# Three-layer compressed interaction network with embedding gathers and a top MLP

A Trainium2 kernel in raw Bass, and a series of changes to it. Each change is traced through the code, then its result is given.

The batch runs as 16 steps in 4 blocks; block 0 and block 3 are unrolled, and blocks 1 and 2 are a `Fori` loop on every engine but Pool, which is fully unrolled. In each step DVE forms 20 pairs of field products in the ring `Z`, ACT rounds them into `Z_high`, Pool or DVE writes the remainder to `Z_low`, and PE multiplies both parts by split weights into `bank_x2`. Meanwhile ACT, PE and DVE compute the first layer of the next tile, and for the next block they stage, transpose and split four quarters of gathered rows into three bf16 parts in `parts`. Pool also issues the embedding gathers of blocks 2 and 3 into the two halves of `emb`. Counting semaphores such as `z_ready`, `z_high_ready`, `used`, `turned` and `gathered_later` order the engines.

## The inputs

The reference program's inputs, by name, type and shape:

~~~text
dense_ctx: float32 [512, 16]
ids: int32 [512, 39]
tbl_0: float32 [125000, 16]
tbl_1: float32 [12500, 16]
tbl_2: float32 [125000, 16]
tbl_3: float32 [125000, 16]
tbl_4: float32 [1250, 16]
tbl_5: float32 [125000, 16]
tbl_6: float32 [125000, 16]
tbl_7: float32 [12500, 16]
tbl_8: float32 [1250, 16]
tbl_9: float32 [125000, 16]
tbl_10: float32 [1000, 16]
tbl_11: float32 [1250, 16]
tbl_12: float32 [1250, 16]
tbl_13: float32 [1250, 16]
tbl_14: float32 [12500, 16]
tbl_15: float32 [12500, 16]
tbl_16: float32 [12500, 16]
tbl_17: float32 [1250, 16]
tbl_18: float32 [1000, 16]
tbl_19: float32 [12500, 16]
tbl_20: float32 [1000, 16]
tbl_21: float32 [1250, 16]
tbl_22: float32 [125000, 16]
tbl_23: float32 [125000, 16]
tbl_24: float32 [1000, 16]
tbl_25: float32 [1000, 16]
tbl_26: float32 [1000, 16]
tbl_27: float32 [12500, 16]
tbl_28: float32 [1000, 16]
tbl_29: float32 [12500, 16]
tbl_30: float32 [1250, 16]
tbl_31: float32 [1000, 16]
tbl_32: float32 [125000, 16]
tbl_33: float32 [1000, 16]
tbl_34: float32 [1250, 16]
tbl_35: float32 [12500, 16]
tbl_36: float32 [125000, 16]
tbl_37: float32 [1250, 16]
tbl_38: float32 [1000, 16]
W_top1: float32 [400, 512]
b_top1: float32 [512]
W_top2: float32 [512, 256]
b_top2: float32 [256]
W_top3: float32 [256, 1]
L0_rec_W0: float32 [128, 1521]
L0_rec_b0: float32 [128]
L0_rec_W1: float32 [128, 4992]
L0_rec_b1: float32 [128]
L0_rec_W2: float32 [128, 4992]
L0_rec_b2: float32 [128]
~~~

## The kernel

This version passes the check below.

~~~python
from contextlib import ExitStack
import numpy as np
import concourse.bass as bass
from concourse import mybir
F32 = mybir.dt.float32
F32R = mybir.dt.float32r
BF16 = mybir.dt.bfloat16
I32 = mybir.dt.int32
ALU = mybir.AluOpType
ACT = mybir.ActivationFunctionType
AX = mybir.AxisListType
BATCH, FIELDS, DIM, HID = 512, 39, 16, 128
P = 128
TILE = 512
ROWS = TILE // DIM
STEPS = BATCH // ROWS
BLOCKS = BATCH // P
PER_BLOCK = STEPS // BLOCKS
G_COLUMNS = FIELDS + 1
PARTS = 3
STACK = PARTS * FIELDS
L0_TILES = 7
J_GROUP, K_GROUP = 8, 16
A_GROUPS = -(-FIELDS // J_GROUP)
B_GROUPS = HID // K_GROUP
PAIRS = A_GROUPS * B_GROUPS // 2
A_PAIRS = B_GROUPS // 2
RING, RING_LOW = 5, 4
SUB = TILE // P
SUB_ROWS = P // DIM
QUART = DIM // 4
TOP1, TOP2 = 512, 256
L2_ROWS = P
LOW_LAG = 3
DMA_INC = 16
CONSTANTS = 7
SEL0, SELA = L0_TILES * STACK, A_GROUPS * P
SEL_COLUMNS = SEL0 + SELA + FIELDS
MEMBERS = L0_TILES * FIELDS
SQUARES = L0_TILES - 1
POOL_DOUBLES = [9, 12, 12, 14] + 2 * [13, 10, 13, 14] + [15, 17, 15, 15]
GATHERS = [0, 10, 10, 10, 9, 18, 7, 7, 7] + 7 * [0]
POOL_START = 6
PREPS = {1: [(0, 0), (1, 1)], 2: [(0, 2), (1, 3)]}
def takers(step):
    first = POOL_START if step == 0 else 0
    n, of = POOL_DOUBLES[step], PAIRS - first
    return ["dve"] * first + ["pool" if (i + 1) * n // of > i * n // of else "dve" for i in range(of)]
def build(nc, ids, tables, dense, w0a, w0b, w1, w2, wt1, wt2, wt3, bias, bt1, bt2, selections, mask, eye, out):
    ctx = ExitStack()
    with ctx:
        def sb(name, shape, dt=F32):
            return ctx.enter_context(nc.sbuf_tensor(name, shape, dt))
        def sem(name):
            return ctx.enter_context(nc.semaphore(name))
        idx = sb("idx", [P, BLOCKS, FIELDS], I32)
        emb = sb("emb", [P, 2, FIELDS * DIM])
        parts = sb("parts", [STACK, 2 * P * DIM], BF16)
        w1_high = sb("w1_high", [P, A_GROUPS * B_GROUPS, HID], F32R)
        w1_low = sb("w1_low", [P, A_GROUPS * B_GROUPS, HID], F32R)
        w0_high = sb("w0_high", [STACK, L0_TILES, HID], F32R)
        w0_low = sb("w0_low", [STACK, L0_TILES, HID], F32R)
        w2_sb = sb("w2_sb", [P, FIELDS, HID])
        Z = sb("Z", [P, RING, 2 * TILE])
        Z_high = sb("Z_high", [P, RING, 2 * TILE], F32R)
        Z_low = sb("Z_low", [P, RING_LOW, 2 * TILE], F32R)
        z0_odd = sb("z0_odd", [STACK, TILE])
        z0_high = sb("z0_high", [STACK, 2, TILE], F32R)
        z0_low = sb("z0_low", [STACK, 2, TILE], F32R)
        x1 = sb("x1", [P, TILE])
        x1_rep = sb("x1_rep", [P, B_GROUPS, TILE])
        x2 = sb("x2", [P, TILE])
        x2T = sb("x2T", [P, SUB, P])
        x0_diag = sb("x0_diag", [P, SUB, SUB_ROWS, G_COLUMNS])
        G = sb("G", [P, G_COLUMNS, L2_ROWS])
        res = sb("res", [P, 3, BATCH])
        prep_sb = sb("prep_sb", [P, P * QUART])
        stage = prep_sb[:, 0:QUART * PARTS * FIELDS].rearrange("p (d a f) -> p d a f", d=QUART, a=PARTS)
        rest = prep_sb[0:STACK, :].rearrange("p (b d) -> p b d", d=QUART)
        part_high = sb("part_high", [STACK, P, QUART], BF16)
        part_mid = sb("part_mid", [STACK, P, QUART], BF16)
        sel_sb = sb("sel_sb", [STACK, SEL_COLUMNS], BF16)
        sel0_sb = sel_sb[:, 0:SEL0].rearrange("p (t m) -> p t m", m=STACK)
        selA_sb = sel_sb[:, SEL0:SEL0 + SELA].rearrange("p (a m) -> p a m", m=P)
        selT_sb = sel_sb[:, SEL0 + SELA:SEL_COLUMNS]
        mask_sb = sb("mask_sb", [P, SUB_ROWS])
        eye_sb = sb("eye_sb", [P, P])
        bias_sb = sb("bias_sb", [P, 4])
        bt1_sb = sb("bt1_sb", [P, TOP1 // P])
        bt2_sb = sb("bt2_sb", [P, TOP2 // P])
        wt3_sb = sb("wt3_sb", [P, TOP2 // P])
        z0 = [x2T[:].rearrange("p a b -> p (a b)")[0:STACK, :], z0_odd[:]]
        w1_stage = Z[:].rearrange("p r c -> p (r c)")[:, 0:A_GROUPS * B_GROUPS * HID]
        setup_flat = G[:].rearrange("p j b -> p (j b)")[0:STACK]
        sel_stage = setup_flat[:, 0:SEL_COLUMNS]
        members = setup_flat[:, SEL_COLUMNS:SEL_COLUMNS + MEMBERS].rearrange("p (t f) -> p t f", f=FIELDS)
        sel_end = SEL_COLUMNS + MEMBERS
        w0_stage, w0b_stage = (setup_flat[:, sel_end + n * L0_TILES * HID:sel_end + (n + 1) * L0_TILES * HID]
                               for n in range(2))
        first = x1_rep[:].rearrange("p b c -> p (b c)").rearrange("p (m c) -> p m c", m=4)
        HALF = P * QUART // 2
        def as_quarter(ap):
            return ap.rearrange("p (b d) -> p b d", d=QUART)
        first_stage = [ap[:, 0:QUART * PARTS * FIELDS].rearrange("p (d a f) -> p d a f", d=QUART, a=PARTS) for ap in
                       (x1[:], x2[:], x2T[:].rearrange("p a b -> p (a b)"),
                        G[:].rearrange("p j b -> p (j b)")[:, G_COLUMNS * L2_ROWS - TILE:])]
        first_rest = [as_quarter(first[0:STACK, m, 0:P * QUART]) for m in range(4)]
        first_high = [as_quarter(first[0:STACK, m, 2 * HALF:3 * HALF].bitcast(BF16)) for m in range(4)]
        first_mid = [as_quarter(first[0:STACK, m, 3 * HALF:4 * HALF].bitcast(BF16)) for m in range(4)]
        top_flat = x1_rep[:].rearrange("p b c -> p (b c)")
        wt1_sb = top_flat[:, 0:2 * TOP1].rearrange("p (c n) -> p c n", c=2)
        wt2_sb = top_flat[:, 2 * TOP1:2 * TOP1 + TOP1 // P * TOP2].rearrange("p (c n) -> p c n", c=TOP1 // P)
        wt1_early = emb[:].rearrange("p a b -> p (a b)")[:, 0:2 * TOP1].rearrange("p (c n) -> p c n", c=2)
        dense_sb = prep_sb[0:DIM, :]
        h_flat = Z[:].rearrange("p r c -> p (r c)")
        h1 = h_flat[:, 0:TOP1 // P * BATCH].rearrange("p (c n) -> p c n", c=TOP1 // P)
        y_sb = h_flat[0:1, (TOP1 + TOP2) // P * BATCH:((TOP1 + TOP2) // P + 1) * BATCH]
        h2 = h_flat[:, TOP1 // P * BATCH:(TOP1 + TOP2) // P * BATCH].rearrange("p (c n) -> p c n", c=TOP2 // P)
        bank = [ctx.enter_context(nc.psum_tensor(f"bank{i}", [P, TILE], F32)) for i in range(8)]
        bank_a, bank_s, bank_x1, bank_x2, bank_r2 = bank[0:2], bank[2:4], bank[4], [bank[5], bank[7]], bank[6]
        bank_h1, bank_l2 = [bank_x1, bank_x2[0], bank_r2, bank_a[0]], bank_a[1]
        idx_in, w1_in, w0_in, w0b_in, w2_in = (sem(n) for n in ("idx_in", "w1_in", "w0_in", "w0b_in", "w2_in"))
        const_in, early_in, top_in, y_out = (sem(n) for n in ("const_in", "early_in", "top_in", "y_out"))
        gathered = [sem("gathered0"), sem("gathered1")] + [sem("gathered_later")] * (BLOCKS - 2)
        w1_high_ready, w1_low_ready, w0_summed, w0_ready, w0_high_ready, w0_low_ready, bias_ready, sel_ready = (
            sem(n) for n in ("w1_high_ready", "w1_low_ready", "w0_summed", "w0_ready", "w0_high_ready",
                             "w0_low_ready", "bias_ready", "sel_ready"))
        taken_off = sem("taken_off")
        stage_ready = sem("stage_ready")
        first_staged = sem("first_staged")
        turned = sem("turned")
        high_ready = sem("high_ready")
        rest_ready = sem("rest_ready")
        mid_ready = sem("mid_ready")
        low_ready = sem("low_ready")
        mid_stacked = sem("mid_stacked")
        parts_ready = sem("parts_ready")
        l0_spread = sem("l0_spread")
        z0_ready = sem("z0_ready")
        z0_high_ready = sem("z0_high_ready")
        z0_low_ready = sem("z0_low_ready")
        l0_high_done = sem("l0_high_done")
        l0_done = sem("l0_done")
        x1_ready = sem("x1_ready")
        x1_spread = [sem(f"x1_spread{i}") for i in range(A_PAIRS)]
        x1_pooled = sem("x1_pooled")
        a_ready = sem("a_ready")
        z_ready = sem("z_ready")
        z_high_ready = sem("z_high_ready")
        z_low_dve = sem("z_low_dve")
        z_low_pool = sem("z_low_pool")
        used = sem("used")
        x2_ready = sem("x2_ready")
        x2_pooled = sem("x2_pooled")
        x0_turned = sem("x0_turned")
        x2_turned = sem("x2_turned")
        diag_ready = sem("diag_ready")
        x2T_ready = sem("x2T_ready")
        g_done = sem("g_done")
        g_ready = sem("g_ready")
        l2_done = sem("l2_done")
        res2_ready = sem("res2_ready")
        h1_done, h1_ready, h2_done, h2_ready, y_done, y_ready = (
            sem(n) for n in ("h1_done", "h1_ready", "h2_done", "h2_ready", "y_done", "y_ready"))
        def wait(eng, semaphore, value):
            if not isinstance(value, int) or value > 0:
                eng.wait_ge(semaphore, value)
        def part_wait(eng):
            eng.wait_ge(const_in, CONSTANTS * DMA_INC)
        def taker(blk, q, i):
            return takers(PER_BLOCK * (blk if isinstance(blk, int) else 1) + q)[i]
        def low_count(who, blk, q, i):
            if not isinstance(blk, int):
                per_block = low_count(who, 2, 0, -1) - low_count(who, 1, 0, -1)
                return (blk - 1) * per_block + low_count_in(who, 1, q, i)
            return low_count_in(who, blk, q, i)
        def low_count_in(who, blk, q, i):
            n = 0
            for step in range(PER_BLOCK * blk + q + 1):
                kinds = takers(step)
                n += sum(k == who for k in (kinds if step < PER_BLOCK * blk + q else kinds[:i + 1]))
            return n
        def before(blk, q, i, back):
            i -= back
            if i < 0:
                i, q = i + PAIRS, q - 1
            if q < 0:
                if isinstance(blk, int) and blk == 0:
                    return None
                q += PER_BLOCK
                blk = blk - 1
            return blk, q, i
        def wait_low(eng, blk, q, i):
            who = taker(blk, q, i)
            eng.wait_ge(z_low_pool if who == "pool" else z_low_dve, low_count(who, blk, q, i))
        def preps(blk, q):
            if isinstance(blk, int) and blk == BLOCKS - 1:
                return []
            return [(late, quarter, 4 * (blk + 1) + quarter)
                    for late, quarter in PREPS.get(q, [])]
        def has_next(blk, q):
            return not (isinstance(blk, int) and PER_BLOCK * blk + q == STEPS - 1)
        def is_step(blk, q, n):
            return isinstance(blk, int) and PER_BLOCK * blk + q == n
        def parity(blk):
            return blk % 2 if isinstance(blk, int) else blk * (-1) + 2
        def tile_columns(blk, q, at=0, size=TILE):
            half = parity(blk)
            if q < 0 or q >= PER_BLOCK:
                half = (1 - half) if isinstance(blk, int) else blk - 1
            return parts[:, bass.ds(half * (P * DIM) + (q % PER_BLOCK) * TILE + at, size)]
        def next_block_columns(blk, quarter):
            half = (1 - parity(blk)) if isinstance(blk, int) else blk - 1
            cols = parts[:, bass.ds(half * (P * DIM), P * DIM)].rearrange("p (b d) -> p b d", d=DIM)
            return cols[:, :, QUART * quarter:QUART * (quarter + 1)]
        block = ctx.enter_context(nc.Block())
        @block.sync
        def _(sp):
            sp.dma_start(idx[:], ids).then_inc(idx_in, DMA_INC)
            for dst, src in ((eye_sb[:], eye), (setup_flat[:, 0:sel_end], selections), (mask_sb[:], mask),
                             (bias_sb[:, 0:3], bias), (bt1_sb[:], bt1), (bt2_sb[:], bt2), (wt3_sb[:], wt3)):
                sp.dma_start(dst, src).then_inc(const_in, DMA_INC)
            sp.dma_start(w1_stage, w1).then_inc(w1_in, DMA_INC)
            sp.dma_start(w0_stage, w0a).then_inc(w0_in, DMA_INC)
            sp.dma_start(w0b_stage, w0b).then_inc(w0b_in, DMA_INC)
            sp.dma_start(w2_sb[:], w2).then_inc(w2_in, DMA_INC)
            def spread_x1(t):
                if isinstance(t, int) and t == 0:
                    sp.wait_ge(x1_ready, 1)
                for pair in range(A_PAIRS):
                    wait(sp, z_ready, PAIRS * (t - 1) + PAIRS - A_PAIRS + pair + 1 if has_tile_before(t) else 0)
                    for b in (2 * pair, 2 * pair + 1):
                        rows = x1[K_GROUP * b:K_GROUP * (b + 1), :]
                        sp.dma_start(x1_rep[:, b, :], rows.unsqueeze(1).to_broadcast([K_GROUP, J_GROUP, TILE])
                                     ).then_inc(x1_spread[pair], DMA_INC)
            def has_tile_before(t):
                return not (isinstance(t, int) and t == 0)
            def steps(blk):
                for q in range(PER_BLOCK):
                    if has_next(blk, q):
                        spread_x1(PER_BLOCK * blk + q + 1)
            spread_x1(0)
            steps(0)
            with sp.Fori(1, BLOCKS - 1) as blk:
                steps(blk)
            sp.wait_ge(parts_ready, 4 * BLOCKS)
            sp.dma_start(wt1_early[:, 0], wt1[0:P, :]).then_inc(early_in, DMA_INC)
            sp.dma_start(wt1_early[0:DIM, 1], wt1[3 * P:3 * P + DIM, :]).then_inc(early_in, DMA_INC)
            sp.dma_start(dense_sb, dense).then_inc(early_in, DMA_INC)
            steps(BLOCKS - 1)
            sp.wait_ge(z_ready, PAIRS * STEPS)
            sp.dma_start(wt1_sb, wt1[P:3 * P, :].rearrange("(c p) n -> p c n", p=P)).then_inc(top_in, DMA_INC)
            sp.dma_start(wt2_sb, wt2.rearrange("(c p) n -> p c n", p=P)).then_inc(top_in, DMA_INC)
            sp.wait_ge(y_ready, 1)
            sp.dma_start(out.rearrange("b o -> o b"), y_sb).then_inc(y_out, DMA_INC)
            sp.wait_ge(y_out, DMA_INC)
        @block.gpsimd
        def _(pool):
            def gather(blk, f):
                pool.indirect_dma_start(emb[:, blk % 2, f * DIM:(f + 1) * DIM], None, tables[f],
                                        bass.IndirectOffsetOnAxis(ap=idx[:, blk, f:f + 1], axis=0)
                                        ).then_inc(gathered[blk], DMA_INC)
            def gather_next():
                blk, f = todo.pop(0)
                if f == 0:
                    pool.wait_ge(turned, 4 * (blk - 1))
                    wait(pool, gathered[blk], (blk - 2) * FIELDS * DMA_INC)
                gather(blk, f)
            pool.wait_ge(idx_in, DMA_INC)
            for b in range(2):
                for f in range(FIELDS):
                    gather(b, f)
            todo = [(b, f) for b in range(2, BLOCKS) for f in range(FIELDS)]
            for step in range(STEPS):
                blk, q = divmod(step, PER_BLOCK)
                for i in range(PAIRS):
                    if taker(blk, q, i) == "pool":
                        pool.wait_ge(z_high_ready, PAIRS * step + i + 1)
                        wait(pool, used, PAIRS * step + i + 1 - RING_LOW)
                        pool.tensor_tensor(Z_low[:, i % RING_LOW, :], Z[:, i % RING, :],
                                           Z_high[:, i % RING, :].bitcast(F32), ALU.subtract).then_inc(z_low_pool, 1)
                    n = GATHERS[step]
                    if (i + 1) * n // PAIRS > i * n // PAIRS:
                        gather_next()
        @block.scalar
        def _(act):
            def copy(dst, src):
                return nc.scalar.copy(dst, src)
            def stage_quarter(rows, quarter, number):
                part_wait(act)
                wait(act, low_ready, number)
                src = rows.rearrange("p (f d) -> p d f", d=DIM)[:, QUART * quarter:QUART * (quarter + 1), :]
                copy(stage, src.unsqueeze(2).to_broadcast([P, QUART, PARTS, FIELDS])).then_inc(stage_ready, 1)
            def quarter_high(number, src, dst):
                act.wait_ge(turned, number + 1)
                if dst is part_high:
                    wait(act, parts_ready, number)
                copy(dst[:], src[0:STACK, :].rearrange("p (d b) -> p b d", d=QUART)).then_inc(high_ready, 1)
            def quarter_mid(number, src, dst):
                act.wait_ge(rest_ready, number + 1)
                copy(dst[:], src).then_inc(mid_ready, 1)
            def quarter_stack(blk, quarter, number):
                cols = next_block_columns(blk, quarter)
                part_wait(act)
                act.wait_ge(low_ready, number + 1)
                copy(cols[0:2 * FIELDS], part_mid[0:2 * FIELDS]).then_inc(mid_stacked, 1)
                part_wait(act)
                act.wait_ge(mid_stacked, number + 1)
                copy(cols[0:FIELDS], part_high[0:FIELDS]).then_inc(parts_ready, 1)
            def square(t, k):
                z = z0[k % 2]
                if k == 0:
                    wait(act, g_done, SUB * (t - 2))
                act.wait_ge(l0_spread, L0_TILES * t + k + 1)
                wait(act, z0_low_ready, L0_TILES * t + max(k - 1, 0))
                nc.scalar.activation(z, bank_s[k % 2][0:STACK, :], ACT.Square).then_inc(z0_ready, 1)
            def square_high(t, k):
                act.wait_ge(z0_ready, L0_TILES * t + k + 1)
                wait(act, l0_high_done, L0_TILES * t + max(k - 1, 0))
                copy(z0_high[:, k % 2, :], z0[k % 2]).then_inc(z0_high_ready, 1)
            def evacuate_x1(t):
                act.wait_ge(l0_done, L0_TILES * (t + 1))
                wait(act, x1_pooled, t)
                nc.scalar.activation(x1[:], bank_x1[:], ACT.Identity, bias=bias_sb[:, 0:1]).then_inc(x1_ready, 1)
            def diagonal(n):
                act.wait_ge(x0_turned, n)
                wait(act, g_done, SUB * (n - 1))
                x0_cols = bank_s[0][:, 0:SUB * FIELDS].rearrange("p (s j) -> p s j", j=FIELDS)
                for b in range(SUB_ROWS):
                    last = nc.scalar.activation(x0_diag[:, :, b, 0:FIELDS], x0_cols, ACT.Copy, scale=mask_sb[:, b:b + 1])
                last.then_inc(diag_ready, 1)
            def evacuate_x2(n, q):
                act.wait_ge(used, PAIRS * n)
                wait(act, x2_turned, n - 1)
                nc.scalar.activation(x2[:], bank_x2[q % 2][:], ACT.Identity,
                                     bias=bias_sb[:, 1:2]).then_inc(x2_ready, 1)
            def evacuate_x2T(n, squares_done):
                act.wait_ge(x2_turned, n)
                wait(act, g_done, SUB * (n - 1))
                wait(act, z0_low_ready, squares_done)
                copy(x2T[:].rearrange("p a b -> p (a b)"), bank_s[1][:]).then_inc(x2T_ready, 1)
            def evacuate_g(n, tile, sub, blocks_done):
                act.wait_ge(g_done, SUB * (n - 1) + sub + 1)
                if tile == 0 and sub == 0:
                    wait(act, l2_done, blocks_done)
                    wait(act, x2_pooled, blocks_done)
                at = ROWS * tile + SUB_ROWS * sub
                copy(G[:, :, at:at + SUB_ROWS].rearrange("p j b -> p b j"),
                     bank_s[sub % 2][:, 0:SUB_ROWS * G_COLUMNS].rearrange("p (b j) -> p b j", j=G_COLUMNS)
                     ).then_inc(g_ready, 1)
            def keep_pooled_x2(number):
                part_wait(act)
                act.wait_ge(g_ready, PER_BLOCK * SUB * (number + 1))
                copy(res[:, 1, bass.ds(number * P, P)], G[:, FIELDS, :]).then_inc(x2_pooled, 1)
            def evacuate_res2(number, src=bank_r2):
                part_wait(act)
                act.wait_ge(l2_done, number + 1)
                nc.scalar.activation(res[:, 2, bass.ds(number * L2_ROWS, L2_ROWS)], src[:, 0:L2_ROWS], ACT.Identity,
                                     bias=bias_sb[:, 3:4]).then_inc(res2_ready, 1)
            act.wait_ge(const_in, CONSTANTS * DMA_INC)
            nc.scalar.mul(bias_sb[:, 3:4], bias_sb[:, 2:3], float(DIM)).then_inc(bias_ready, 1)
            copy(sel_sb[:], sel_stage).then_inc(sel_ready, 1)
            copy(x0_diag[:, :, :, FIELDS], mask_sb[:].unsqueeze(1).to_broadcast([P, SUB, SUB_ROWS]))
            act.wait_ge(w1_in, DMA_INC)
            copy(w1_high[:].rearrange("p t h -> p (t h)"), w1_stage).then_inc(w1_high_ready, 1)
            act.wait_ge(w0_ready, 1)
            copy(w0_high[:].rearrange("p t h -> p (t h)"), w0_stage).then_inc(w0_high_ready, 1)
            for m in range(4):
                quarter_high(m, bank[m], first_high[m])
            for m in range(4):
                quarter_mid(m, first_rest[m], first_mid[m])
            for m in range(4):
                act.wait_ge(mid_stacked, m + 1)
                copy(next_block_columns(-1, m)[0:FIELDS], first_high[m][0:FIELDS]).then_inc(parts_ready, 1)
            for k in range(L0_TILES):
                square(0, k)
                square_high(0, k)
            evacuate_x1(0)
            act.wait_ge(bias_ready, 1)
            def steps(blk, next_rows=None, next_gathered=None, next_count=None):
                for q in range(PER_BLOCK):
                    n = PER_BLOCK * blk + q
                    t = n + 1
                    todo = preps(blk, q)
                    for i in range(PAIRS):
                        if i == 4 and not is_step(blk, q, 0):
                            evacuate_x2(n, q - 1)
                        for k in range(L0_TILES):
                            if i == 4 + k and has_next(blk, q):
                                square(t, k)
                        if i == 13 and has_next(blk, q):
                            evacuate_x1(t)
                        for late, quarter, number in todo:
                            if i == (0, 11)[late]:
                                if quarter == 0:
                                    act.wait_ge(next_gathered, next_count)
                                stage_quarter(next_rows, quarter, number)
                            if i == (5, 15)[late]:
                                quarter_high(number, bank_x2[(q - 1) % 2], part_high)
                            if i == (7, 17)[late]:
                                quarter_mid(number, rest, part_mid)
                            if i == (9, 19)[late]:
                                quarter_stack(blk, quarter, number)
                        if not is_step(blk, q, 0):
                            if i == 13:
                                diagonal(n)
                                evacuate_x2T(n, L0_TILES * (t + 1 if has_next(blk, q) else STEPS))
                            if q == 1 and not is_step(blk, q, 1):
                                if i == 14:
                                    keep_pooled_x2(blk - 1)
                                if i == 16:
                                    evacuate_res2(blk - 1)
                            if i >= 16:
                                evacuate_g(n, (q - 1) % PER_BLOCK, i - 16, blk)
                        act.wait_ge(z_ready, PAIRS * n + i + 1)
                        wait(act, used, PAIRS * n + i + 1 - RING)
                        copy(Z_high[:, i % RING, :], Z[:, i % RING, :]).then_inc(z_high_ready, 1)
                        for k in range(L0_TILES):
                            if i == 4 + k and has_next(blk, q):
                                square_high(t, k)
            steps(0, emb[:, 1, :], gathered[1], FIELDS * DMA_INC)
            emb_flat = emb[:].rearrange("p a b -> p (a b)")
            with act.Fori(1, BLOCKS - 1) as blk:
                steps(blk, emb_flat[:, bass.ds((blk - 1) * (FIELDS * DIM), FIELDS * DIM)],
                      gathered[2], blk * (FIELDS * DMA_INC))
            steps(BLOCKS - 1)
            n = STEPS
            evacuate_x2(n, n - 1)
            diagonal(n)
            evacuate_x2T(n, L0_TILES * STEPS)
            for sub in range(SUB):
                evacuate_g(n, PER_BLOCK - 1, sub, 0)
            keep_pooled_x2(BLOCKS - 1)
            evacuate_res2(BLOCKS - 1, bank_l2)
            for m in range(TOP1 // P):
                act.wait_ge(h1_done, m + 1)
                nc.scalar.activation(h1[:, m, :], bank_h1[m][:], ACT.Relu, bias=bt1_sb[:, m:m + 1]).then_inc(h1_ready, 1)
            for m in range(TOP2 // P):
                act.wait_ge(h2_done, m + 1)
                nc.scalar.activation(h2[:, m, :], bank_s[m][:], ACT.Relu, bias=bt2_sb[:, m:m + 1]).then_inc(h2_ready, 1)
            act.wait_ge(y_done, 1)
            copy(y_sb, bank_l2[0:1, :]).then_inc(y_ready, 1)
        @block.vector
        def _(dve):
            def quarter_rest(number, src, high, dst):
                dve.wait_ge(high_ready, number + 1)
                nc.vector.tensor_tensor(dst, src[0:STACK, :].rearrange("p (d b) -> p b d", d=QUART), high[:],
                                        ALU.subtract).then_inc(rest_ready, 1)
            def quarter_low(blk, quarter, number, src, mid):
                cols = next_block_columns(blk, quarter)
                dve.wait_ge(mid_ready, number + 1)
                if quarter == 0 and not (isinstance(blk, int) and blk <= 0):
                    dve.wait_ge(x0_turned, PER_BLOCK * blk)
                nc.vector.tensor_tensor(cols, src, mid[:], ALU.subtract).then_inc(low_ready, 1)
            def l0_low(t, k):
                wait(dve, l0_done, L0_TILES * t + max(k - 1, 0))
                dve.wait_ge(z0_high_ready, L0_TILES * t + k + 1)
                nc.vector.tensor_tensor(z0_low[:, k % 2, :], z0[k % 2], z0_high[:, k % 2, :].bitcast(F32),
                                        ALU.subtract).then_inc(z0_low_ready, 1)
            def pool_x1(t):
                part_wait(dve)
                dve.wait_ge(x1_ready, t + 1)
                nc.vector.reduce_sum(res[:, 0, bass.ds(t * ROWS, ROWS)],
                                     x1[:].rearrange("p (b d) -> p b d", d=DIM), AX.X).then_inc(x1_pooled, 1)
            def low_part(at):
                blk, q, i = at
                n = PER_BLOCK * blk + q
                dve.wait_ge(z_high_ready, PAIRS * n + i + 1)
                wait(dve, used, PAIRS * n + i + 1 - RING_LOW)
                nc.vector.tensor_tensor(Z_low[:, i % RING_LOW, :], Z[:, i % RING, :], Z_high[:, i % RING, :].bitcast(F32),
                                        ALU.subtract).then_inc(z_low_dve, 1)
            dve.wait_ge(w0_in, DMA_INC)
            dve.wait_ge(w0b_in, DMA_INC)
            nc.vector.tensor_tensor(w0_stage, w0_stage, w0b_stage, ALU.add).then_inc(w0_summed, 1)
            dve.wait_ge(w0_summed, 1)
            nc.vector.tensor_scalar(w0_stage, w0_stage, 0.5, None, ALU.mult).then_inc(w0_summed, 1)
            dve.wait_ge(taken_off, 1)
            squares = w0_stage[0:FIELDS, SQUARES * HID:(SQUARES + 1) * HID]
            nc.vector.tensor_tensor(squares, squares, bank_x1[0:FIELDS, 0:HID], ALU.subtract).then_inc(w0_ready, 1)
            dve.wait_ge(w0_high_ready, 1)
            nc.vector.tensor_tensor(w0_low[:].rearrange("p t h -> p (t h)"), w0_stage,
                                    w0_high[:].rearrange("p t h -> p (t h)").bitcast(F32), ALU.subtract).then_inc(w0_low_ready, 1)
            dve.wait_ge(w1_high_ready, 1)
            nc.vector.tensor_tensor(w1_low[:].rearrange("p t h -> p (t h)"), w1_stage,
                                    w1_high[:].rearrange("p t h -> p (t h)").bitcast(F32), ALU.subtract).then_inc(w1_low_ready, 1)
            dve.wait_ge(gathered[0], FIELDS * DMA_INC)
            first_rows = emb[:, 0, :].rearrange("p (f d) -> p d f", d=DIM)
            for m in range(4):
                nc.vector.tensor_copy(first_stage[m], first_rows[:, QUART * m:QUART * (m + 1), :].unsqueeze(2)
                                      .to_broadcast([P, QUART, PARTS, FIELDS])).then_inc(first_staged, 1)
            for m in range(4):
                quarter_rest(m, bank[m], first_high[m], first_rest[m])
            for m in range(4):
                quarter_low(-1, m, m, first_rest[m], first_mid[m])
                dve.wait_ge(low_ready, m + 1)
                nc.vector.tensor_copy(next_block_columns(-1, m)[0:2 * FIELDS],
                                      first_mid[m][0:2 * FIELDS]).then_inc(mid_stacked, 1)
            dve.wait_ge(const_in, CONSTANTS * DMA_INC)
            for k in range(L0_TILES):
                l0_low(0, k)
            pool_x1(0)
            def steps(blk):
                for q in range(PER_BLOCK):
                    n = PER_BLOCK * blk + q
                    t = n + 1
                    todo = preps(blk, q)
                    for i in range(PAIRS):
                        if has_next(blk, q):
                            for k in range(L0_TILES):
                                if i == 6 + k:
                                    l0_low(t, k)
                            if i == 15:
                                pool_x1(t)
                        for late, quarter, number in todo:
                            if i == (6, 16)[late]:
                                quarter_rest(number, bank_x2[(q - 1) % 2], part_high, rest)
                            if i == (9, 19)[late]:
                                quarter_low(blk, quarter, number, rest, part_mid)
                        a, b = i // A_PAIRS, 2 * (i % A_PAIRS)
                        if i % A_PAIRS == 0:
                            dve.wait_ge(a_ready, A_GROUPS * n + a + 1)
                        if i < A_PAIRS:
                            dve.wait_ge(x1_spread[i], 2 * DMA_INC * (n + 1))
                        last_user = before(blk, q, i, RING)
                        if last_user is not None:
                            wait_low(dve, *last_user)
                        nc.vector.tensor_tensor(
                            Z[:, i % RING, :].rearrange("p (u c) -> p u c", u=2),
                            bank_a[(q + a) % 2][:].unsqueeze(1).to_broadcast([P, 2, TILE]),
                            x1_rep[:, b:b + 2, :], ALU.mult).then_inc(z_ready, 1)
                        due = before(blk, q, i, LOW_LAG)
                        if due is not None and taker(*due) == "dve":
                            low_part(due)
            steps(0)
            with dve.Fori(1, BLOCKS - 1) as blk:
                steps(blk)
            steps(BLOCKS - 1)
            for i in range(PAIRS - LOW_LAG, PAIRS):
                if taker(BLOCKS - 1, PER_BLOCK - 1, i) == "dve":
                    low_part((BLOCKS - 1, PER_BLOCK - 1, i))
        @block.tensor
        def _(pe):
            mm = nc.tensor.matmul
            def turn_quarter(src, dst):
                for d in range(QUART):
                    last = nc.tensor.transpose(dst[0:STACK, P * d:P * (d + 1)],
                                               src[:, d].rearrange("p a f -> p (a f)"), eye_sb[:])
                last.then_inc(turned, 1)
            def l0_select(blk, q, k):
                mm(bank_s[k % 2][0:STACK, :], sel0_sb[:, k, :], tile_columns(blk, q),
                   start=True, stop=True).then_inc(l0_spread, 1)
            def l0_high(t, k):
                if k == 0:
                    wait(pe, x1_ready, t)
                pe.wait_ge(z0_high_ready, L0_TILES * t + k + 1)
                mm(bank_x1[:], w0_low[:, k, :], z0_high[:, k % 2, :], start=(k == 0), stop=False)
                mm(bank_x1[:], w0_high[:, k, :], z0_high[:, k % 2, :],
                   start=False, stop=False).then_inc(l0_high_done, 1)
            def l0_low(t, k):
                pe.wait_ge(z0_low_ready, L0_TILES * t + k + 1)
                mm(bank_x1[:], w0_high[:, k, :], z0_low[:, k % 2, :],
                   start=False, stop=(k == L0_TILES - 1)).then_inc(l0_done, 1)
            def select_fields(blk, q, a):
                mm(bank_a[(q + a) % 2][:], selA_sb[:, a, :], tile_columns(blk, q),
                   start=True, stop=True).then_inc(a_ready, 1)
            def high_products(n, q, i):
                pe.wait_ge(z_high_ready, PAIRS * n + i + 1)
                for u in range(2):
                    for w in (w1_high, w1_low):
                        mm(bank_x2[q % 2][:], w[:, 2 * i + u, :], Z_high[:, i % RING, u * TILE:(u + 1) * TILE],
                           start=(i == 0 and u == 0 and w is w1_high), stop=False)
            def low_products(at):
                blk, q, i = at
                wait_low(pe, blk, q, i)
                for u in range(2):
                    last = mm(bank_x2[q % 2][:], w1_high[:, 2 * i + u, :], Z_low[:, i % RING_LOW, u * TILE:(u + 1) * TILE],
                              start=False, stop=(i == PAIRS - 1 and u == 1))
                last.then_inc(used, 1)
            def turn_x0(blk, q):
                for s in range(SUB):
                    last = mm(bank_s[0][:, s * FIELDS:(s + 1) * FIELDS], tile_columns(blk, q - 1, s * P, P),
                              selT_sb[:], start=True, stop=True)
                last.then_inc(x0_turned, 1)
            def turn_x2(n):
                pe.wait_ge(x2_ready, n)
                for s in range(SUB):
                    last = nc.tensor.transpose(bank_s[1][:, s * P:(s + 1) * P], x2[:, s * P:(s + 1) * P], eye_sb[:])
                last.then_inc(x2_turned, 1)
            def g_product(n, sub):
                if sub == 0:
                    pe.wait_ge(diag_ready, n)
                    pe.wait_ge(x2T_ready, n)
                if sub >= 2:
                    pe.wait_ge(g_ready, SUB * (n - 1) + sub - 1)
                mm(bank_s[sub % 2][:, 0:SUB_ROWS * G_COLUMNS], x2T[:, sub, :],
                   x0_diag[:, sub].rearrange("p b j -> p (b j)"), start=True, stop=True).then_inc(g_done, 1)
            def l2_product(number, j, dst=bank_r2):
                if j == 0:
                    pe.wait_ge(g_ready, PER_BLOCK * SUB * (number + 1))
                    wait(pe, res2_ready, number)
                last = mm(dst[:, 0:L2_ROWS], w2_sb[:, j, :], G[:, j, :], start=(j == 0), stop=(j == FIELDS - 1))
                if j == FIELDS - 1:
                    last.then_inc(l2_done, 1)
            pe.wait_ge(const_in, CONSTANTS * DMA_INC)
            pe.wait_ge(w0_summed, 2)
            for k in range(L0_TILES):
                last = mm(bank_x1[0:FIELDS, 0:HID], members[:, k, :], w0_stage[:, k * HID:(k + 1) * HID],
                          start=(k == 0), stop=(k == L0_TILES - 1))
            last.then_inc(taken_off, 1)
            for m in range(4):
                pe.wait_ge(first_staged, m + 1)
                turn_quarter(first_stage[m], bank[m])
            pe.wait_ge(parts_ready, 4)
            pe.wait_ge(sel_ready, 1)
            pe.wait_ge(w0_low_ready, 1)
            for k in range(L0_TILES):
                if k >= 2:
                    pe.wait_ge(z0_ready, k - 1)
                l0_select(0, 0, k)
                if k >= 1:
                    l0_high(0, k - 1)
                if k >= 2:
                    l0_low(0, k - 2)
            l0_high(0, L0_TILES - 1)
            for k in range(L0_TILES - 2, L0_TILES):
                l0_low(0, k)
            for a in range(2):
                select_fields(0, 0, a)
            pe.wait_ge(w1_low_ready, 1)
            pe.wait_ge(w2_in, DMA_INC)
            def quarters_before(blk, q):
                if not PREPS.get(q - 1) or (isinstance(blk, int) and blk == BLOCKS - 1):
                    return None
                return 4 * (blk + 1) + PREPS[q - 1][-1][1] + 1
            def free_of_step_before(blk, q, b):
                n = PER_BLOCK * blk + q
                if is_step(blk, q, 0) or is_step(blk, q, 1):
                    pe.wait_ge(z0_ready, L0_TILES * (n + 1) - b)
                else:
                    pe.wait_ge(g_ready, SUB * (n - 1) - 1 + b)
            def steps(blk):
                for q in range(PER_BLOCK):
                    n = PER_BLOCK * blk + q
                    t = n + 1
                    todo = preps(blk, q)
                    for i in range(PAIRS):
                        if has_next(blk, q):
                            if i == 0:
                                if q == PER_BLOCK - 1:
                                    pe.wait_ge(parts_ready, t + 4)
                                free_of_step_before(blk, q, 0)
                                l0_select(blk, q + 1, 0)
                                free_of_step_before(blk, q, 1)
                                l0_select(blk, q + 1, 1)
                            for k in range(L0_TILES):
                                if i == 2 + k:
                                    if k + 2 < L0_TILES:
                                        pe.wait_ge(z0_ready, L0_TILES * t + k + 1)
                                        l0_select(blk, q + 1, k + 2)
                                    l0_high(t, k)
                                if i == 3 + k:
                                    l0_low(t, k)
                        for late, quarter, number in todo:
                            if i == (1, 11)[late]:
                                wait(pe, x2_ready, n)
                                pe.wait_ge(stage_ready, number - 3)
                                turn_quarter(stage, bank_x2[(q - 1) % 2])
                        if not is_step(blk, q, 0):
                            if i == 9:
                                if has_next(blk, q):
                                    pe.wait_ge(z0_ready, L0_TILES * t + L0_TILES)
                                else:
                                    free_of_step_before(blk, q, 0)
                                turn_x0(blk, q)
                            if i == 10:
                                if has_next(blk, q):
                                    pe.wait_ge(z0_ready, L0_TILES * t + L0_TILES - 1)
                                else:
                                    free_of_step_before(blk, q, 1)
                                turn_x2(n)
                            if 13 <= i < 13 + SUB:
                                g_product(n, i - 13)
                            if q == 1 and not is_step(blk, q, 1):
                                for j in range(3 * i, min(3 * i + 3, FIELDS)):
                                    l2_product(blk - 1, j)
                        if i % A_PAIRS == 1:
                            a = i // A_PAIRS
                            if a + 2 < A_GROUPS or has_next(blk, q):
                                pe.wait_ge(z_ready, PAIRS * n + A_PAIRS * (a + 1))
                                if a + 2 < A_GROUPS:
                                    select_fields(blk, q, a + 2)
                                else:
                                    select_fields(blk, q + 1, a + 2 - A_GROUPS)
                        if not has_next(blk, q) and i in (12, 14, 16):
                            top1_early((i - 12) // 2)
                        if i == 0:
                            wait(pe, x2_ready, n - 1)
                            if quarters_before(blk, q) is not None:
                                pe.wait_ge(rest_ready, quarters_before(blk, q))
                        high_products(n, q, i)
                        late = before(blk, q, i, 1)
                        if late is not None:
                            low_products(late)
            def top1(m, c, weights, start=False, stop=False):
                rows = P if c < 3 else DIM
                rhs = res[:, c, :] if c < 3 else dense_sb
                return mm(bank_h1[m][:], weights[0:rows, m * P:(m + 1) * P], rhs, start=start, stop=stop)
            def top1_early(m):
                pe.wait_ge(early_in, 3 * DMA_INC)
                pe.wait_ge(x1_pooled, STEPS)
                top1(m, 0, wt1_early[:, 0], start=True)
                top1(m, 3, wt1_early[:, 1])
            steps(0)
            with pe.Fori(1, BLOCKS - 1) as blk:
                steps(blk)
            steps(BLOCKS - 1)
            free_of_step_before(BLOCKS, 0, 0)
            turn_x0(BLOCKS, 0)
            low_products((BLOCKS - 1, PER_BLOCK - 1, PAIRS - 1))
            free_of_step_before(BLOCKS, 0, 1)
            pe.wait_ge(z_ready, PAIRS * STEPS)
            top1_early(3)
            turn_x2(STEPS)
            pe.wait_ge(top_in, 2 * DMA_INC)
            for sub in range(SUB):
                g_product(STEPS, sub)
            for j in range(FIELDS):
                l2_product(BLOCKS - 1, j, bank_l2)
            pe.wait_ge(x2_pooled, BLOCKS)
            for m in range(TOP1 // P):
                top1(m, 1, wt1_sb[:, 0])
            pe.wait_ge(res2_ready, BLOCKS)
            for m in range(TOP1 // P):
                top1(m, 2, wt1_sb[:, 1], stop=True).then_inc(h1_done, 1)
            for c in range(TOP1 // P):
                pe.wait_ge(h1_ready, c + 1)
                for m in range(TOP2 // P):
                    last = mm(bank_s[m][:], wt2_sb[:, c, m * P:(m + 1) * P], h1[:, c, :], start=(c == 0), stop=(c == 3))
                    if c == TOP1 // P - 1:
                        last.then_inc(h2_done, 1)
            for c in range(TOP2 // P):
                pe.wait_ge(h2_ready, c + 1)
                last = mm(bank_l2[0:1, :], wt3_sb[:, c:c + 1], h2[:, c, :], start=(c == 0), stop=(c == 1))
            last.then_inc(y_done, 1)
def layouts(v):
    f = np.arange(FIELDS)
    w0 = v["L0_rec_W0"].reshape(HID, FIELDS, FIELDS)
    w0a = np.zeros((STACK, L0_TILES, HID), np.float32)
    w0b = np.zeros((STACK, L0_TILES, HID), np.float32)
    sel0 = np.zeros((STACK, L0_TILES, STACK), np.float32)
    members = np.zeros((STACK, L0_TILES, FIELDS), np.float32)
    shifts = list(range(1, FIELDS // 2)) + [0, FIELDS // 2]
    for n, shift in enumerate(shifts):
        tile, rep = divmod(n, PARTS)
        g = (f + shift) % FIELDS
        w0a[rep * FIELDS + f, tile] = w0[:, f, g].T
        w0b[rep * FIELDS + f, tile] = w0[:, g, f].T
        for field in (f, g):
            for part in range(PARTS):
                sel0[part * FIELDS + field, tile, rep * FIELDS + f] = 1
            if shift:
                members[rep * FIELDS + f, tile, field] = 1
    selA = np.zeros((STACK, A_GROUPS, P), np.float32)
    for a in range(A_GROUPS):
        for p in range(P):
            j = J_GROUP * a + p % J_GROUP
            if j < FIELDS:
                selA[[j, j + FIELDS, j + 2 * FIELDS], a, p] = 1
    selT = np.tile(np.eye(FIELDS, dtype=np.float32), (PARTS, 1))
    w1 = np.zeros((HID, A_GROUPS * J_GROUP, HID), np.float32)
    w1[:, :FIELDS] = v["L0_rec_W1"].reshape(HID, FIELDS, HID)
    w1 = w1.reshape(HID, A_GROUPS, J_GROUP, B_GROUPS, K_GROUP).transpose(4, 2, 1, 3, 0).reshape(P, -1)
    return {
        "ids": v["ids"].reshape(BLOCKS, P, FIELDS).transpose(1, 0, 2),
        "dense": v["dense_ctx"].T,
        "w0a": w0a.reshape(STACK, -1),
        "w0b": w0b.reshape(STACK, -1),
        "w1": w1,
        "w2": v["L0_rec_W2"].reshape(HID, FIELDS, HID).transpose(2, 1, 0),
        "wt1": v["W_top1"],
        "wt2": v["W_top2"],
        "wt3": v["W_top3"].reshape(TOP2 // P, P).T,
        "bias": np.stack([v["L0_rec_b0"], v["L0_rec_b1"], v["L0_rec_b2"]], axis=1),
        "bt1": v["b_top1"].reshape(TOP1 // P, P).T,
        "bt2": v["b_top2"].reshape(TOP2 // P, P).T,
        "selections": np.concatenate([sel0.reshape(STACK, -1), selA.reshape(STACK, -1), selT,
                                      members.reshape(STACK, -1)], axis=1),
        "mask": np.repeat(np.eye(SUB_ROWS, dtype=np.float32), DIM, axis=0),
        "eye": np.eye(P, dtype=np.float32),
    }
def kernel(**inputs):
    import concourse.bacc as bacc
    from concourse.bass_utils import run_bass_kernel_spmd
    v = {k: np.asarray(a) for k, a in inputs.items()}
    nc = bacc.Bacc("TRN2", target_bir_lowering=False, num_devices=1)
    arrays = {}
    def given(name, a):
        arrays[name] = np.ascontiguousarray(a)
        return nc.dram_tensor(name, a.shape, mybir.dt.from_np(a.dtype), kind="ExternalInput").ap()
    args = {k: given(f"in_{k}", a) for k, a in layouts(v).items()}
    tables = [given(f"in_tbl_{f}", v[f"tbl_{f}"]) for f in range(FIELDS)]
    out = nc.dram_tensor("out_y", (BATCH, 1), F32, kind="ExternalOutput").ap()
    build(nc, tables=tables, out=out, **args)
    return run_bass_kernel_spmd(nc, [arrays], core_ids=[0]).results[0]["out_y"]
~~~

## The check

Each version is built for the chip and then run in the instruction-level simulator with its race detector on. The run must end, and the outputs must be finite and agree with the reference within bounds. A version can fail by a data race (a PSUM bank conflict among them), a semaphore race, a deadlock, NaN or inf, wrong values, a read of memory that it has not written, or a refusal by the build. The simulator fills memory that was never written with NaN and refuses most reads of bytes that still belong to an earlier tile.

## Change 1, to the kernel above

~~~diff
--- before.py
+++ after.py
@@ -279,8 +279,7 @@
                         wait(pool, used, PAIRS * step + i + 1 - RING_LOW)
                         pool.tensor_tensor(Z_low[:, i % RING_LOW, :], Z[:, i % RING, :],
                                            Z_high[:, i % RING, :].bitcast(F32), ALU.subtract).then_inc(z_low_pool, 1)
-                    n = GATHERS[step]
-                    if (i + 1) * n // PAIRS > i * n // PAIRS:
+                    if todo and step > 0 and i % 5 in ((0, 2, 4) if step < 4 else (0, 2)):
                         gather_next()
         @block.scalar
         def _(act):
~~~

The change replaces the `GATHERS` table in the Pool loop by a rule on `step` and `i % 5` that issues twelve gathers a step in steps 1 to 3 and at most eight afterwards. Two things are to be checked: whether the first gather of block 3 waits until its half of `emb` is free, and whether each block's last gather is issued before Pool needs a `z_high_ready` count behind ACT's `next_gathered` wait.

For block 3, `gather_next` begins with `pool.wait_ge(turned, 4 * (blk - 1))`, here 8, and a wait for 624 on `gathered_later`. Block 3 goes to `emb[:, 1]`, last read by ACT's staging copies of quarters 4 to 7. PE turns each of those after its `stage_ready` count, so `turned` 8 follows all four reads and the half is free.

Steps 1 to 3 issue 36 gathers, and step 4 issues block 2's last three at pairs 0, 2 and 5, ahead of ACT's wait at step 5. Block 3 gets five in step 4 and eight in each of steps 5 to 8, which is 37. ACT's wait for 78 × 16 = 1248 stands at step 9, pair 0, before that pair's copy, with `z_high_ready` at 180. Pool issues one more gather at pair 0, reaching 1232; the last is due at pair 2. Between them, the 10 in `POOL_DOUBLES` for step 9 gives Pool pair 1, whose wait needs 182. ACT waits for the last gather and Pool for ACT's copies of pairs 0 and 1, so both stop.

Verdict: it deadlocks.

Result: the version deadlocked.

~~~text
DeadlockException: Deadlock detected!
simulate(): machine quiescent with 13 timeline(s) still parked — deadlock:
  Core 0: PL waits for ACT, ACT waits for PL.
  The program has branches, so an instruction said to be still to come may never run.
  Core 0: PL is stuck at I-1072 (EventSemaphore, just before kernel.py:280): z_high_ready (Sem144) is 180 and must be >= 182. ACT I-2007 (TensorCopy, kernel.py:287) adds 1 on each pass of its loop, and ACT is stuck in that loop at I-2217; 159 more instructions would add to it.
  Core 0: ACT is stuck at I-2217 (EventSemaphore, just before kernel.py:287): gathered_later (Sem111) is 1232 and must be >= 1248. PL I-1076 (DMACopy, kernel.py:260) would add 16, but comes 3 instructions after I-1072, where PL is stuck.
[cut]
~~~

## Change 2, to the kernel above

This one passes the check and is taken as given; a later change starts from it.

~~~diff
--- before.py
+++ after.py
@@ -549,9 +549,11 @@
             def l0_select(blk, q, k):
                 mm(bank_s[k % 2][0:STACK, :], sel0_sb[:, k, :], tile_columns(blk, q),
                    start=True, stop=True).then_inc(l0_spread, 1)
-            def l0_high(t, k):
+            def l0_high(t, k, rest_needed=None):
                 if k == 0:
                     wait(pe, x1_ready, t)
+                    if rest_needed is not None:
+                        pe.wait_ge(rest_ready, rest_needed)
                 pe.wait_ge(z0_high_ready, L0_TILES * t + k + 1)
                 mm(bank_x1[:], w0_low[:, k, :], z0_high[:, k % 2, :], start=(k == 0), stop=False)
                 mm(bank_x1[:], w0_high[:, k, :], z0_high[:, k % 2, :],
~~~

## Change 3, on top of change 2

~~~diff
--- before.py
+++ after.py
@@ -119,6 +119,7 @@
         bank = [ctx.enter_context(nc.psum_tensor(f"bank{i}", [P, TILE], F32)) for i in range(8)]
         bank_a, bank_s, bank_x1, bank_x2, bank_r2 = bank[0:2], bank[2:4], bank[4], [bank[5], bank[7]], bank[6]
         bank_h1, bank_l2 = [bank_x1, bank_x2[0], bank_r2, bank_a[0]], bank_a[1]
+        bank_prep = [bank_r2, bank_x1]
         idx_in, w1_in, w0_in, w0b_in, w2_in = (sem(n) for n in ("idx_in", "w1_in", "w0_in", "w0b_in", "w2_in"))
         const_in, early_in, top_in, y_out = (sem(n) for n in ("const_in", "early_in", "top_in", "y_out"))
         gathered = [sem("gathered0"), sem("gathered1")] + [sem("gathered_later")] * (BLOCKS - 2)
@@ -197,7 +198,7 @@
             if isinstance(blk, int) and blk == BLOCKS - 1:
                 return []
             return [(late, quarter, 4 * (blk + 1) + quarter)
-                    for late, quarter in PREPS.get(q, [])]
+                    for late, quarter in {0: [(1, 0)], 1: [(1, 1)], 2: [(0, 2), (1, 3)]}.get(q, [])]
         def has_next(blk, q):
             return not (isinstance(blk, int) and PER_BLOCK * blk + q == STEPS - 1)
         def is_step(blk, q, n):
@@ -279,8 +280,7 @@
                         wait(pool, used, PAIRS * step + i + 1 - RING_LOW)
                         pool.tensor_tensor(Z_low[:, i % RING_LOW, :], Z[:, i % RING, :],
                                            Z_high[:, i % RING, :].bitcast(F32), ALU.subtract).then_inc(z_low_pool, 1)
-                    n = GATHERS[step]
-                    if (i + 1) * n // PAIRS > i * n // PAIRS:
+                    if todo and step > 0 and (i % 3 != 2 if step < 4 else i % 2 == 0):
                         gather_next()
         @block.scalar
         def _(act):
@@ -314,10 +314,9 @@
                 act.wait_ge(l0_spread, L0_TILES * t + k + 1)
                 wait(act, z0_low_ready, L0_TILES * t + max(k - 1, 0))
                 nc.scalar.activation(z, bank_s[k % 2][0:STACK, :], ACT.Square).then_inc(z0_ready, 1)
-            def square_high(t, k):
                 act.wait_ge(z0_ready, L0_TILES * t + k + 1)
                 wait(act, l0_high_done, L0_TILES * t + max(k - 1, 0))
-                copy(z0_high[:, k % 2, :], z0[k % 2]).then_inc(z0_high_ready, 1)
+                copy(z0_high[:, k % 2, :], z).then_inc(z0_high_ready, 1)
             def evacuate_x1(t):
                 act.wait_ge(l0_done, L0_TILES * (t + 1))
                 wait(act, x1_pooled, t)
@@ -374,7 +373,6 @@
                 copy(next_block_columns(-1, m)[0:FIELDS], first_high[m][0:FIELDS]).then_inc(parts_ready, 1)
             for k in range(L0_TILES):
                 square(0, k)
-                square_high(0, k)
             evacuate_x1(0)
             act.wait_ge(bias_ready, 1)
             def steps(blk, next_rows=None, next_gathered=None, next_count=None):
@@ -396,7 +394,7 @@
                                     act.wait_ge(next_gathered, next_count)
                                 stage_quarter(next_rows, quarter, number)
                             if i == (5, 15)[late]:
-                                quarter_high(number, bank_x2[(q - 1) % 2], part_high)
+                                quarter_high(number, bank_prep[late], part_high)
                             if i == (7, 17)[late]:
                                 quarter_mid(number, rest, part_mid)
                             if i == (9, 19)[late]:
@@ -415,9 +413,6 @@
                         act.wait_ge(z_ready, PAIRS * n + i + 1)
                         wait(act, used, PAIRS * n + i + 1 - RING)
                         copy(Z_high[:, i % RING, :], Z[:, i % RING, :]).then_inc(z_high_ready, 1)
-                        for k in range(L0_TILES):
-                            if i == 4 + k and has_next(blk, q):
-                                square_high(t, k)
             steps(0, emb[:, 1, :], gathered[1], FIELDS * DMA_INC)
             emb_flat = emb[:].rearrange("p a b -> p (a b)")
             with act.Fori(1, BLOCKS - 1) as blk:
@@ -513,7 +508,7 @@
                                 pool_x1(t)
                         for late, quarter, number in todo:
                             if i == (6, 16)[late]:
-                                quarter_rest(number, bank_x2[(q - 1) % 2], part_high, rest)
+                                quarter_rest(number, bank_prep[late], part_high, rest)
                             if i == (9, 19)[late]:
                                 quarter_low(blk, quarter, number, rest, part_mid)
                         a, b = i // A_PAIRS, 2 * (i % A_PAIRS)
@@ -630,10 +625,10 @@
                 select_fields(0, 0, a)
             pe.wait_ge(w1_low_ready, 1)
             pe.wait_ge(w2_in, DMA_INC)
-            def quarters_before(blk, q):
-                if not PREPS.get(q - 1) or (isinstance(blk, int) and blk == BLOCKS - 1):
+            def turned_before(blk, q):
+                if q == 0 or (isinstance(blk, int) and blk == BLOCKS - 1):
                     return None
-                return 4 * (blk + 1) + PREPS[q - 1][-1][1] + 1
+                return 4 * (blk + 1) + (1, 2, 4)[q - 1]
             def free_of_step_before(blk, q, b):
                 n = PER_BLOCK * blk + q
                 if is_step(blk, q, 0) or is_step(blk, q, 1):
@@ -659,14 +654,17 @@
                                     if k + 2 < L0_TILES:
                                         pe.wait_ge(z0_ready, L0_TILES * t + k + 1)
                                         l0_select(blk, q + 1, k + 2)
-                                    l0_high(t, k)
+                                    l0_high(t, k, turned_before(blk, q))
                                 if i == 3 + k:
                                     l0_low(t, k)
                         for late, quarter, number in todo:
                             if i == (1, 11)[late]:
-                                wait(pe, x2_ready, n)
+                                if late:
+                                    pe.wait_ge(x1_ready, t + 1)
+                                else:
+                                    wait(pe, res2_ready, blk)
                                 pe.wait_ge(stage_ready, number - 3)
-                                turn_quarter(stage, bank_x2[(q - 1) % 2])
+                                turn_quarter(stage, bank_prep[late])
                         if not is_step(blk, q, 0):
                             if i == 9:
                                 if has_next(blk, q):
@@ -697,8 +695,6 @@
                             top1_early((i - 12) // 2)
                         if i == 0:
                             wait(pe, x2_ready, n - 1)
-                            if quarters_before(blk, q) is not None:
-                                pe.wait_ge(rest_ready, quarters_before(blk, q))
                         high_products(n, q, i)
                         late = before(blk, q, i, 1)
                         if late is not None:
~~~

The change moves quarter turns from `bank_x2` to `bank_r2` and `bank_x1`, starts them at step 0 of a block, reschedules the gathers, and folds `square_high` into `square`. Two things are to be checked: whether `res2_ready`, `x1_ready` and `rest_ready` separate every two uses of `bank_prep`, and whether the waits now met earlier by ACT and PE can all be satisfied.

`bank_x1` takes the `late` quarters at pair 11 of q = 0, 1 and 2, after `pe.wait_ge(x1_ready, t + 1)`, so `evacuate_x1(t)` has read it. The last reader is `quarter_rest`; the next step's `l0_high` with `k` 0 waits for `rest_ready` 4(blk + 1) plus 1, 2 or 4, which covers every quarter turned into `bank_x1` so far. `bank_r2` takes quarter 2 after `wait(pe, res2_ready, blk)`, hence after `evacuate_res2(blk - 1)`. The next `l2_product` follows PE's plus-4 wait at q = 3. All uses are separated.

PE at pair 11 waits for ACT's pair 13, which needs copies through pair 12 and so `used` 20n + 8; PE has already issued low products through pair 9, giving 20n + 10. The folded `square` at pair 4 + k needs `l0_high` of k − 2, issued at PE's pair k. PE's `rest_ready` waits at pair 2 name quarters that DVE splits at pair 16 of the step before or earlier, from transposes that PE has already issued. Fourteen gathers a step in steps 1 to 3 and at most ten afterwards put block 2's last at step 3, pair 15, and block 3's at step 7, pair 10. ACT's waits for them stand at pair 11 of steps 4 and 8, so every wait can be met.

Verdict: it passes the check.

Result: the version passed the check.

## Change 4, on top of change 3

~~~diff
--- before.py
+++ after.py
@@ -38,10 +38,8 @@
 SEL_COLUMNS = SEL0 + SELA + FIELDS
 MEMBERS = L0_TILES * FIELDS
 SQUARES = L0_TILES - 1
-POOL_DOUBLES = [9, 12, 12, 14] + 2 * [13, 10, 13, 14] + [15, 17, 15, 15]
-GATHERS = [0, 10, 10, 10, 9, 18, 7, 7, 7] + 7 * [0]
+POOL_DOUBLES = [9, 11, 11, 12] + 2 * [12, 13, 12, 12] + [15, 15, 15, 15]
 POOL_START = 6
-PREPS = {1: [(0, 0), (1, 1)], 2: [(0, 2), (1, 3)]}
 def takers(step):
     first = POOL_START if step == 0 else 0
     n, of = POOL_DOUBLES[step], PAIRS - first
@@ -280,7 +278,7 @@
                         wait(pool, used, PAIRS * step + i + 1 - RING_LOW)
                         pool.tensor_tensor(Z_low[:, i % RING_LOW, :], Z[:, i % RING, :],
                                            Z_high[:, i % RING, :].bitcast(F32), ALU.subtract).then_inc(z_low_pool, 1)
-                    if todo and step > 0 and (i % 3 != 2 if step < 4 else i % 2 == 0):
+                    if todo and step > 0 and i % 5 in ((0, 2, 4) if step < 4 else (0, 2)):
                         gather_next()
         @block.scalar
         def _(act):
~~~

The change alters `POOL_DOUBLES`, deletes `GATHERS` and `PREPS`, and issues twelve gathers a step in steps 1 to 3 and at most eight from then on. Two things are to be checked: whether `low_count` matches the increments of `z_low_pool` and `z_low_dve` across the `Fori` boundaries, and whether all of a block's gathers can be issued before ACT's `next_gathered` wait at pair 11 of step 0 of a block.

Inside `Fori`, `taker` uses steps 4 to 7, and `low_count` uses a `per_block` of 12 + 13 + 12 + 12 = 49 for Pool and 31 for DVE. Steps 8 to 11 repeat those numbers. Pairs carried out of step 3 are described by step 7's pattern, and both entries are 12. For pair 19 at `blk` 1 the formula gives 92 − 49 = 43, which is 9 + 11 + 11 + 12, the true Pool count. The counts match.

Steps 1 to 3 issue 36 gathers, and block 2's last leaves at step 4, pair 5, before ACT's wait at pair 11. Block 3 gets five in step 4 and eight in each of steps 5 to 7, which is 29. At step 8, pair 11, ACT waits for 1248 with `z_high_ready` at 160 + 11 = 171. Pool adds gathers at pairs 0, 2, 5, 7 and 10, so 73 in all, or 1168. Pair 11 is Pool's own under 12 of 20, and its wait needs 172. That copy stands behind ACT's wait, and the five missing gathers stand behind Pool's, so both engines stay parked.

Verdict: it deadlocks.

Result: the version deadlocked.

~~~text
DeadlockException: Deadlock detected!
simulate(): machine quiescent with 5 timeline(s) still parked — deadlock:
  Core 0: PL waits for ACT, ACT waits for PL.
  The program has branches, so an instruction said to be still to come may never run.
  Core 0: PL is stuck at I-1024 (EventSemaphore, just before kernel.py:279): z_high_ready (Sem144) is 171 and must be >= 172. ACT I-1983 (TensorCopy, kernel.py:286) adds 1 on each pass of its loop, and ACT is stuck in that loop at I-2111; 159 more instructions would add to it.
  Core 0: ACT is stuck at I-2111 (EventSemaphore, just before kernel.py:286): gathered_later (Sem111) is 1168 and must be >= 1248. PL I-1028 (DMACopy, kernel.py:259) would add 16, but comes 3 instructions after I-1024, where PL is stuck; 4 more instructions would add to it.
[cut]
~~~

## Change 5, on top of change 3

~~~diff
--- before.py
+++ after.py
@@ -38,10 +38,8 @@
 SEL_COLUMNS = SEL0 + SELA + FIELDS
 MEMBERS = L0_TILES * FIELDS
 SQUARES = L0_TILES - 1
-POOL_DOUBLES = [9, 12, 12, 14] + 2 * [13, 10, 13, 14] + [15, 17, 15, 15]
-GATHERS = [0, 10, 10, 10, 9, 18, 7, 7, 7] + 7 * [0]
+POOL_DOUBLES = [9, 11, 11, 12] + 2 * [12, 13, 12, 12] + [15, 15, 15, 15]
 POOL_START = 6
-PREPS = {1: [(0, 0), (1, 1)], 2: [(0, 2), (1, 3)]}
 def takers(step):
     first = POOL_START if step == 0 else 0
     n, of = POOL_DOUBLES[step], PAIRS - first
@@ -394,7 +392,7 @@
                                     act.wait_ge(next_gathered, next_count)
                                 stage_quarter(next_rows, quarter, number)
                             if i == (5, 15)[late]:
-                                quarter_high(number, bank_prep[late], part_high)
+                                quarter_high(number, bank_x2[(q - 1) % 2], part_high)
                             if i == (7, 17)[late]:
                                 quarter_mid(number, rest, part_mid)
                             if i == (9, 19)[late]:
~~~

The change alters `POOL_DOUBLES`, deletes `GATHERS` and `PREPS`, and makes the in-loop call of `quarter_high` read `bank_x2[(q - 1) % 2]`. Two things are to be checked: whether `low_count` agrees with the new split between Pool and DVE at the `Fori` boundaries, and whether the bank that `quarter_high` reads holds, at every step, the quarter that `turned` announces.

`POOL_DOUBLES` holds 12, 13, 12, 12 for steps 4 to 7 and again for steps 8 to 11, so `per_block` is 49 for Pool and 31 for DVE in both trips. Step 3, whose last pairs are carried into `Fori`, has 12 like step 7. For its pair 19 the formula gives 92 − 49 = 43, equal to 9 + 11 + 11 + 12. The split and the counts agree.

At step 0 `preps` yields quarter 0 with `late` 1. PE runs `turn_quarter(stage, bank_prep[late])` at pair 11, so the transposes land in `bank_x1`, and `turned` reaches 5. ACT's `quarter_high` at pair 15 waits for that count but reads `bank_x2[(q - 1) % 2]`, which for q = 0 is `bank_x2[1]`, that is `bank[7]`. Step 0's products go to `bank_x2[0]`, and the opening transposes used `bank[0]` to `bank[3]`. PE's first write to `bank[7]` is `high_products` of step 1, which needs `z_high_ready` 21, a copy ACT issues after this read. ACT therefore reads a bank that nothing has written. On a chip it would take leftover contents as the quarter's high part.

Verdict: it reads memory that it has not written, or goes out of bounds.

Result: the version read memory that it had not written, or went out of bounds.

~~~text
RuntimeError: Attempt to read data for psum tensor bank7 (id: 8) accessed memory that's uninitialized
~~~
